# A change to a kernel

A Trainium2 kernel in raw Bass. Each change is traced through the code before it is run; then its result is given, and at the end why.

## The inputs

The reference program's inputs, by name, type and shape:

~~~text
L0_attn_hidden_states: float32 [2, 1024, 256]
L0_attn_Wx: float32 [128, 256]
L0_attn_bx: float32 [128]
L0_attn_Wz: float32 [512, 256]
L0_attn_bz: float32 [512]
L0_attn_conv_w: float32 [512, 1, 4]
L0_attn_conv_b: float32 [512]
L0_attn_WB: float32 [128, 256]
L0_attn_WC: float32 [512, 256]
L0_attn_Wdt_down: float32 [128, 256]
L0_attn_Wdt: float32 [512, 128]
L0_attn_bdt: float32 [512]
L0_attn_A_log: float32 [512, 16]
L0_attn_D: float32 [512]
L0_attn_Wout: float32 [256, 512]
L0_attn_bout: float32 [256]
L0_ffn_gate_kernel: float32 [256, 8]
L0_ffn_w0_kernel: float32 [8, 256, 512]
L0_ffn_w1_kernel: float32 [8, 256, 512]
L0_ffn_wo_kernel: float32 [8, 512, 256]
L0_c: float32 [2, 256]
L0_wmod: float32 [256, 1536]
~~~

## The kernel

This version passes the check below. Parts that the changes do not touch are left out, as marked.

~~~python
from contextlib import ExitStack
import numpy as np
import concourse.bass as bass
from concourse import mybir
F32 = mybir.dt.float32
BF16 = mybir.dt.bfloat16
U32 = mybir.dt.uint32
I32 = mybir.dt.int32
ALU = mybir.AluOpType
ACT = mybir.ActivationFunctionType
AX = mybir.AxisListType
P = 128
NB = 2
L = 1024
DM = 256
DIN = 512
# ... lines 17 to 19 left out
NE = 8
MLP = 512
T = NB * L
NT = T // P
NTB = L // P
KD = DM // P
CH = DIN // P
HF = 512
BLK = P // DS
NG = NB * CH
# ... lines 30 to 35 left out
RC = 4
NS = (2 * T - NE) // P + NE
EPS = 1e-5
XW = DM + 5
BX, CB, BDT, DD, BZ, CW, AL = 0, CH, 2 * CH, 3 * CH, 4 * CH, 5 * CH, 5 * CH + CH * DC
# ... lines 41 to 48 stand in the diff
        def sb(name, shape, dt=F32):
# ... lines 50 to 56 stand in the diff
        PS = ctx.enter_context(nc.psum_tensor("PS", [P, 8, HF], F32))
        x_tok = sb("x_tok", [P, NT, DM])
        hT = sb("hT", [P, KD, T])
        uT = sb("uT", [P, NB * CH, L])
        col = sb("col", [P, NCOL])
# ... lines 62 to 66 left out
        ident = sb("ident", [P, P])
        iota8 = sb("iota8", [P, NE])
        iota_s = sb("iota_s", [P, NS])
        tri_f = sb("tri_f", [P, P])
        zrow = sb("zrow", [P, ZS * XW])
        since = sb("since", [P, 1])
        Dcol = sb("Dcol", [P, NB * CH])
        modc = sb("modc", [P, 6 * KD, NB])
        grow = sb("grow", [P, NB, 4, DM])
        row = sb("row", [P, DM])
# ... lines 77 to 85 stand in the diff
        btab = sb("btab", [P, NS])
        ptab = sb("ptab", [P, NS], U32)
        nhalf = sb("nhalf", [P, NT])
        stat = sb("stat", [P, NT, 6])
# ... lines 90 to 96 stand in the diff
            def take(n, dt=F32):
                words = n if dt is not BF16 else n // 2
                a = area[:, at[0]:at[0] + words]
                at[0] += words
                assert at[0] <= size, at[0]
                return a if dt is F32 else a.bitcast(dt)
            return take
        take = carve(Y, NB * CH * L)
# ... lines 105 to 116 left out
        take = carve(pool, POOL)
# ... lines 118 to 130 left out
        szT = Y[:, :].rearrange("p (g n) -> p g n", n=L)
        take = carve(pool, POOL)
# ... lines 133 to 135 left out
        du = take(2 * L).rearrange("p (r n) -> p r n", r=2)
        dbu = take(2 * L).rearrange("p (r n) -> p r n", r=2)
        hst = take(2 * L).rearrange("p (r n) -> p r n", r=2)
        prod = take(RC * L).rearrange("p (r n) -> p r n", r=RC)
        crep = hT[:, :, :].rearrange("p k n -> p (k n)").rearrange("p (r n) -> p r n", r=RC)
# ... lines 141 to 169 stand in the diff
        xgT = take(2 * KD * P).rearrange("p (r k n) -> p r k n", r=2, k=KD)
        sil = take(2 * MLP).rearrange("p (r n) -> p r n", r=2)
        inter = take(2 * MLP).rearrange("p (r n) -> p r n", r=2)
        intT = take(2 * MLP).rearrange("p (r k n) -> p r k n", r=2, k=KM)
        yo = take(2 * DM).rearrange("p (r n) -> p r n", r=2)
        gsel = take(2 * DM).rearrange("p (r n) -> p r n", r=2)
        x_in, small_in, w_in, sels_in = sem("x_in"), sem("small_in"), sem("w_in"), sem("sels_in")
        silu_c, c_wide, mod_mm, mod_step = sem("silu_c"), sem("c_wide"), sem("mod_mm"), sem("mod_step")
# ... lines 178 to 185 left out
        sp_abs, sp_exp, sp_w, sp_ln, sp_k, sp_sub, sp_min = (
            sem(n) for n in ("sp_abs", "sp_exp", "sp_w", "sp_ln", "sp_k", "sp_sub", "sp_min"))
        dt_free, delta_done, du_done = sem("dt_free"), sem("delta_done"), sem("du_done")
        B_hi, B_rest, B_mid, B_lo = (sem(n) for n in ("B_hi", "B_rest", "B_mid", "B_lo"))
        B_out, C_out = sem("B_out"), [sem("C_out0"), sem("C_out1")]
        a_over, b_over, c_over, passed = sem("a_over"), sem("b_over"), sem("c_over"), sem("passed")
        sel_done, stk_free = sem("sel_done"), sem("stk_free")
        stk_in, crep_in = [sem("stk_in0"), sem("stk_in1")], [sem(f"crep_in{h}") for h in range(RC)]
# ... lines 194 to 204 stand in the diff
        x2_out, noted, meta_done, gsel_done, yo_free, added = (sem(n) for n in ("x2_out", "noted", "meta_done", "gsel_done", "yo_free", "added"))
# ... lines 206 to 212 stand in the diff
        @block.sync
        def _(sp):
            sp.dma_start(x_tok[:, :, :], x_dram).then_inc(x_in, 16)
            sp.dma_start(cT_sb, cT.rearrange("(k p) n -> p k n", p=P)).then_inc(small_in, 16)
            sp.dma_start(wmod_sb, wmod.rearrange("(k p) n -> p k n", p=P)).then_inc(small_in, 16)
            sp.dma_start(ident[:, :], consts[:, 0:P]).then_inc(small_in, 16)
            sp.dma_start(iota8[:, :], consts[:, CI8:CI8 + NE]).then_inc(small_in, 16)
# ... lines 220 to 229 left out
            for dst, src in ((wdd_sb, wdd), (wB_sb, wB), (wC_sb, wC), (wz_sb[:, :, :], wz),
                             (wout_sb[:, :, :], wout), (gate_sb[:, :, :], gate)):
                sp.dma_start(dst, src.rearrange("(k p) n -> p k n", p=P)).then_inc(w_in, 16)
            sp.dma_start(wdt_sb, wdt).then_inc(w_in, 16)
            sp.dma_start(row[:, :], rows).then_inc(w_in, 16)
            sp.wait_ge(acol_turned, 1)
            sp.dma_start(A_dram.rearrange("(n k) s -> n (k s)", k=BLK), aturn).then_inc(acol_out, 16)
            sp.dma_start(state_rows[0:PARTS * 32, :], sels.rearrange("p (j m) -> p j m", j=4)[:, :, 0:BLK]).then_inc(sels_in, 16)
# ... lines 238 to 246 stand in the diff
            sp.sem_inc(B_out, 16)
            sp.wait_ge(mod_step, 9)
            with sp.Fori(0, NB) as b:
                def C_to_dram(c):
                    sp.wait_ge(C_copied, b * CH + (c + 2))
                    sp.dma_start(C_dram[bass.ds(b * DIN + c * P, P), :], C_st[:, c % 2, :]).then_inc(C_out[c % 2], 16)
# ... lines 253 to 261 left out
                sp.dma_start(B_dram[bass.ds(b * DXB, P), :, :], B_parts).then_inc(B_out, 16)
                for c in range(CH):
# ... lines 264 to 271 stand in the diff
                             B_dram[bass.ds((g2 * 2 + r) * 32, 32), :, :].rearrange("i a n -> a i n")).then_inc(stk_in[r], 16)
            def C_of(g2, last):
                for r in range(2):
                    for k in range(DS):
                        sp.wait_ge(prod_done, g2 * (2 * DS) + (r * DS + k + 1))
# ... lines 277 to 282 stand in the diff
            B_of(0, 0)
            with sp.Fori(0, NG // 2 - 1) as g2:
                C_of(g2, False)
            C_of(NG // 2 - 1, True)
            sp.wait_ge(b_over, 4)
# ... lines 288 to 313 stand in the diff
            pe.transpose(PS[0:DIN // BLK, 7, 0:P], col[:, AL:NCOL], ident[:, :]).then_inc(acol_mm, 1)
# ... lines 315 to 445 left out
            with pe.Fori(0, NG // 2 - 1) as g2:
                blocks_of(g2, False)
# ... lines 448 to 476 stand in the diff
                pe.wait_ge(xT_done, s2 * 2 + (r + 1))
                for k in range(KD):
                    m = pe.transpose(PS[:, 0, P * k:P * k + P], xg[:, r, P * k:P * k + P], ident[:, :])
# ... lines 480 to 497 left out
            def outward(s2, r):
# ... lines 499 to 501 left out
                for k in range(KM):
# ... lines 503 to 509 stand in the diff
            pe.sem_inc(inter_done, 2)
            pe.sem_inc(iT_done, 1)
            pe.sem_inc(yo_done, 2)
# ... lines 513 to 531 left out
        def _(act):
# ... lines 533 to 615 left out
            def skip(g2, r):
                chunk = uT[:, bass.ds(g2 * 2 + r, 1), :]
# ... lines 618 to 627 left out
            with act.Fori(1, NG // 2) as g2:
                decays_of(g2, False)
# ... lines 630 to 643 stand in the diff
                act.wait_ge(h01_mm, s2 * 2 + (r + 1))
                act.activation(xgT[:, r], PS[:, 0, 0:DM].rearrange("p (k n) -> p k n", k=KD),
                               ACT.Copy).then_inc(xT_done, 1)
            def silu_h(s2, r):
# ... lines 648 to 654 stand in the diff
            silu_h(0, 0)
            with act.Fori(0, SPAIRS) as s2:
# ... lines 657 to 663 left out
        def _(dve):
# ... lines 665 to 712 left out
            with dve.Fori(0, NB) as b:
                for j in range(2):
                    dve.wait_ge(turned, b * 2 + (j + 1))
                    for t in range(4):
                        at = b * NTB + (4 * j + t)
# ... lines 718 to 720 left out
            with dve.Fori(0, NB) as b:
# ... lines 722 to 728 left out
                def delta_of(c):
# ... lines 730 to 735 left out
                    chunk = delta[:, bass.ds(b * CH + c, 1), :]
# ... lines 737 to 762 left out
                delta_of(2)
# ... lines 764 to 769 stand in the diff
                n = r * DS + k
# ... lines 771 to 774 left out
                dve.tensor_tensor(dbu[:, k % 2, :], pair(4), du[:, r, :], ALU.mult).then_inc(dbu_done, 1)
            def scan(g2, r, k):
# ... lines 777 to 780 left out
                dve.tensor_tensor_scan(hst[:, k % 2, :], pair(2 * (k % 2)), dbu[:, k % 2, :], 0.0,
                                       ALU.mult, ALU.add).then_inc(scan_done, 1)
            with dve.Fori(0, NG // 2) as g2:
                for r in range(2):
# ... lines 785 to 787 left out
                        scan(g2, r, k - 1)
# ... lines 789 to 916 stand in the diff
                dve.wait_ge(h01_mm, s2 * 2 + (r + 3))
                dve.wait_ge(iT_mm, s2 * 2 + (r + 1))
                dve.tensor_tensor(inter[:, r, :], sil[:, r, :], PS[:, 3 + 2 * r, :], ALU.mult).then_inc(inter_done, 1)
            def take_inter(s2, r):
                dve.wait_ge(iT_mm, s2 * 2 + (r + 3))
                dve.wait_ge(oe_mm, s2 * 2 + (r + 1))
                dve.tensor_copy(intT[:, r].rearrange("p k n -> p (k n)"), PS[:, 1, :]).then_inc(iT_done, 1)
            def noted_of(s2, r):
                slot = bass.ds(s2 * 2 + r, 1)
# ... lines 926 to 932 left out
            def leave(s2, r):
                slot = bass.ds(s2 * 2 + r, 1)
                dve.wait_ge(meta_done, s2 * 8 + 4 * (r + 1))
                dve.wait_ge(yo_done, s2 * 2 + (r + 1))
                dve.scalar_tensor_tensor(gsel[:, r, :], grow[:, 1, 1, :], btab[:, slot], grow[:, 0, 1, :],
                                         ALU.mult, ALU.add).then_inc(gsel_done, 1)
                dve.wait_ge(gsel_done, s2 * 2 + (r + 1))
                dve.wait_ge(oe_mm, s2 * 2 + (r + 3))
# ... lines 941 to 949 stand in the diff
            noted_of(0, 1)
            gate_h(0, 0)
            with dve.Fori(0, SPAIRS) as s2:
# ... lines 953 to 967 left out
        def _(gp):
# ... lines 969 to 976 left out
            def times_u(g2, r):
                gp.tensor_tensor(du[:, r:r + 1, :], delta[:, bass.ds(g2 * 2 + r, 1), :], uT[:, bass.ds(g2 * 2 + r, 1), :],
                                 ALU.mult).then_inc(du_done, 1)
            def weigh(g2, r, k):
                n = r * DS + k
                gp.wait_ge(scan_done, g2 * (2 * DS) + (n + 3))
# ... lines 983 to 1022 stand in the diff
                gp.wait_ge(yo_done, 2 + slot + 1)
                if slot:
                    gp.wait_ge(added, 16 * slot)
                    gp.sem_inc(yo_free, 1)
                gp.indirect_dma_start(out=out, out_offset=bass.IndirectOffsetOnAxis(ap=ptab[:, slot:slot + 1], axis=0),
                                      in_=yo[:, slot % 2, :], in_offset=None, bounds_check=T - 1, oob_is_err=False,
                                      compute_op=ALU.add).then_inc(added, 16)
            gp.wait_ge(added, 16 * NS)
def kernel(**inputs):
# ... lines 1032 to 1036 left out
    at = {k.replace("attn_", ""): v for k, v in a.items()}
# ... lines 1038 to 1066 left out
    for name, v in arrays.items():
        v = _np.ascontiguousarray(v)
        feeds[f"in_{name}"] = v
        args.append(nc.dram_tensor(f"in_{name}", v.shape, _mybir.dt.from_np(v.dtype), kind="ExternalInput").ap())
    args.append(nc.dram_tensor("out", (T, DM), _mybir.dt.float32, kind="ExternalOutput").ap())
# ... lines 1072 to 1074 left out
~~~

## The check

Each version is built for the chip and then run in the instruction-level simulator with its race detector on. The run must end, and the outputs must be finite and agree with the reference within bounds. A version can fail by a data race, a semaphore race, a deadlock, NaN or inf, wrong values, a read of memory that it has not written, or a refusal by the build. The simulator fills memory that was never written with NaN and refuses most reads of bytes that still belong to an earlier tile.

## Change 1, to the kernel above

~~~diff
--- before.py
+++ after.py
@@ -41,8 +41,12 @@
 NCOL = AL + DIN // BLK
 CI8, CIS, CYW, CTRI = P, P + NE, P + NE + NS, P + NE + NS + 2 * P - BLK
 SPAIRS = (NS - 3) // 2
-ZS = 3
-assert NS % 2 and NS % ZS == 0
+XR = NE * T + 8 * P
+ZS = 4
+NZ = XR // (ZS * P)
+NQ = 4
+TQ = NT // NQ
+assert NS % 2 and XR % (ZS * P) == 0 and NZ >= NG * 4
 def adaln_mamba_moe(nc, x, cols, rows, consts, sels, cT, wmod, wx, wz, wB, wC, wdd, wdt, wout, gate, w0, w1, wo, out):
     ctx = ExitStack()
     with ctx:
@@ -50,7 +54,7 @@
             return ctx.enter_context(nc.sbuf_tensor(name, shape, dt))
         def sem(name):
             return ctx.enter_context(nc.semaphore(name))
-        xs_dram = nc.dram_tensor("expert_in_scratch", (NS * P, XW), F32, kind="Internal").ap()
+        xs_dram = nc.dram_tensor("expert_in_scratch", (XR, XW), F32, kind="Internal").ap()
         B_dram = nc.dram_tensor("B_parts_scratch", (NB * DXB, PARTS, L), BF16, kind="Internal").ap()
         A_dram = nc.dram_tensor("A_scratch", (DIN, DS), F32, kind="Internal").ap()
         C_dram = nc.dram_tensor("C_scratch", (NB * DIN, L), F32, kind="Internal").ap()
@@ -77,9 +81,11 @@
         gate_sb = sb("gate_sb", [P, KD, NE])
         wz_sb = sb("wz_sb", [P, KD, DIN])
         wout_sb = sb("wout_sb", [P, CH, DM])
+        wout0 = sb("wout0", [P, CH, DM])
         w12 = sb("w12", [P, 4, NT])
         posu = sb("posu", [P, 2, NT], U32)
         etab = sb("etab", [P, NS], I32)
+        rtab = sb("rtab", [P, NS], I32)
         ef = sb("ef", [P, NS])
         wsel = sb("wsel", [P, NS])
         wtab = sb("wtab", [P, NS])
@@ -90,7 +96,7 @@
         mv = sb("mv", [P, NT, 2])
         rstd = sb("rstd", [P, NT])
         Y = sb("Y", [P, NB * CH * L])
-        POOL = 20 * 1024
+        POOL = 2 * NE * KD * MLP + NT * XW
         pool = sb("pool", [P, POOL])
         def carve(area, size):
             at = [0]
@@ -141,29 +147,31 @@
         take = carve(pool, POOL)
         w0_sb = take(NE * KD * MLP).rearrange("p (e k n) -> p e k n", e=NE, k=KD)
         w1_sb = take(NE * KD * MLP).rearrange("p (e k n) -> p e k n", e=NE, k=KD)
-        v_st = take(2 * DIN).rearrange("p (r k n) -> p r k n", r=2, k=CH)
-        x2n = take(2 * DM).rearrange("p (r n) -> p r n", r=2)
-        x2m = take(2 * DM).rearrange("p (r n) -> p r n", r=2)
+        h2row = take(NT * XW).rearrange("p (t n) -> p t n", t=NT)
+        take = carve(hT[:, :, :].rearrange("p k n -> p (k n)"), KD * T)
+        x2n = take(TQ * DM).rearrange("p (r n) -> p r n", r=TQ)
         h2s = take(2 * KD * P).rearrange("p (r k n) -> p r k n", r=2, k=KD)
         top8 = take(NT * 8).rearrange("p (t n) -> p t n", t=NT)
-        idxf = take(NT * 8).rearrange("p (t n) -> p t n", t=NT)
         i8 = take(NT * 8, U32).rearrange("p (t n) -> p t n", t=NT)
+        idx2 = take(NT * 2).rearrange("p (q i t) -> p q i t", q=NQ, i=2)
         lgt = take(NT * NE).rearrange("p (t n) -> p t n", t=NT)
-        oh = take(2 * NT * NE).rearrange("p (r t n) -> p r t n", r=2, t=NT)
-        take = carve(Y, NB * CH * L)
-        ohs = take(NT * NE, BF16)
+        oh = take(2 * NT * NE).rearrange("p (q i t n) -> p q i t n", q=NQ, i=2, t=TQ)
+        ohp = take(2 * NT * NE).rearrange("p (q i t n) -> p q i t n", q=NQ, i=2, t=TQ)
+        ohs = take(NT * NE, BF16).rearrange("p (t n) -> p t n", t=NT)
+        sums = take(NQ * NE, BF16).rearrange("p (q n) -> p q n", q=NQ)
+        gsum = take(NQ * NE).rearrange("p (q n) -> p q n", q=NQ)
         tri = take(P, BF16)
         ones = take(P, BF16)
-        tots = take(NT * NE).rearrange("p (t n) -> p t n", t=NT)
-        pre = take((NT + 1) * NE).rearrange("p (t n) -> p t n", t=NT + 1)
+        onef = take(NE)
+        e_rows = take(NE)
+        place = take(NT * NE).rearrange("p (t n) -> p t n", t=NT)
+        posf = take(2 * NT).rearrange("p (q i t) -> p q i t", q=NQ, i=2)
         cnt = take(NE)
         cnti = take(NE, I32)
-        off = take(NE + 1)
-        offr = take(NE)
-        place = take(NT * NE).rearrange("p (t n) -> p t n", t=NT)
-        ohp = take(2 * NT * NE).rearrange("p (r t n) -> p r t n", r=2, t=NT)
-        posf = take(2 * NT).rearrange("p (r t) -> p r t", r=2)
-        h2row = uT[:, :, :].rearrange("p c n -> p (c n)")[:, 0:NT * XW].rearrange("p (t n) -> p t n", t=NT)
+        off = take(NE)
+        fall = take(NE)
+        reach = take((NE - 1) * NS).rearrange("p (j s) -> p j s", s=NS)
+        rf = take(NS)
         wo_sb = Y[:, :].rearrange("p (e k n) -> p e k n", e=NE, k=KM)
         take = carve(uT[:, :, :].rearrange("p c n -> p (c n)"), NB * CH * L)
         xg = take(2 * XW).rearrange("p (r n) -> p r n", r=2)
@@ -194,11 +202,13 @@
         brep_mm, exp_done, dbu_done, ud_done = sem("brep_mm"), sem("exp_done"), sem("dbu_done"), sem("ud_done")
         scan_done, prod_done, ysum_done, yev_done = sem("scan_done"), sem("prod_done"), sem("ysum_done"), sem("yev_done")
         d_done, zero_rows, xs_zeroed, z_mm, sz_done = (sem(n) for n in ("d_done", "zero_rows", "xs_zeroed", "z_mm", "sz_done"))
-        v_done, o_mm, x2_step, aggr2_done, rstd2_done = (
-            sem(n) for n in ("v_done", "o_mm", "x2_step", "aggr2_done", "rstd2_done"))
-        m_step, kept, h2_mm, h2_done, g_mm = (sem(n) for n in ("m_step", "kept", "h2_mm", "h2_done", "g_mm"))
-        route_step, count_mm, ex_done, max_done, index_done = (
-            sem(n) for n in ("route_step", "count_mm", "ex_done", "max_done", "index_done"))
+        folded, gated, bout_done = (sem(n) for n in ("folded", "gated", "bout_done"))
+        regated = sem("regated")
+        o_mm, x2_step, stat2_done, aggr2_done, rstd2_done, centred = (
+            sem(n) for n in ("o_mm", "x2_step", "stat2_done", "aggr2_done", "rstd2_done", "centred"))
+        h2_rows, h2_mm, h2_done, g_mm = (sem(n) for n in ("h2_rows", "h2_mm", "h2_done", "g_mm"))
+        route_step, gap_done, ex_done, max_done, index_done, picked, rank_mm, rank_read, count_mm = (
+            sem(n) for n in ("route_step", "gap_done", "ex_done", "max_done", "index_done", "picked", "rank_mm", "rank_read", "count_mm"))
         w01_in, wo_in, sent, xg_in = sem("w01_in"), sem("wo_in"), sem("sent"), [sem("xg_in0"), sem("xg_in1")]
         xT_mm, xT_done, h0_mm, h01_mm, sil_done, inter_done = (sem(n) for n in ("xT_mm", "xT_done", "h0_mm", "h01_mm", "sil_done", "inter_done"))
         iT_mm, iT_done, oe_mm, yo_done = (sem(n) for n in ("iT_mm", "iT_done", "oe_mm", "yo_done"))
@@ -206,7 +216,6 @@
         placed = sem("placed")
         def pair(bank):
             return PS[:, bank:bank + 2, :].rearrange("p a n -> p (a n)")
-        ROUTE = dict(gap=5, picked=8, weights=14)
         x_dram = x.rearrange("(t p) n -> p t n", p=P)
         out_dram = out.rearrange("(t p) n -> p t n", p=P)
         block = ctx.enter_context(nc.Block())
@@ -238,9 +247,6 @@
             sp.wait_ge(zero_rows, 4)
             sp.wait_ge(acol_out, 16)
             sp.dma_start(acol[:, :, :], A_dram.rearrange("(c p) s -> p c s", p=P)).then_inc(acol_in, 16)
-            for i in range(NS // ZS):
-                sp.dma_start(xs_dram[ZS * P * i:ZS * P * i + ZS * P, :].rearrange("(n p) c -> p n c", p=P),
-                             zrow[:, :].rearrange("p (n c) -> p n c", c=XW)).then_inc(xs_zeroed, 16)
             for r in range(2):
                 sp.sem_inc(C_out[r], 16)
                 sp.sem_inc(taps_in[r], 16)
@@ -264,8 +270,14 @@
                     C_to_dram(c)
             for landed, n in [(B_out, NB)] + [(o, NB * CH // 2) for o in C_out]:
                 sp.wait_ge(landed, 16 * (1 + n))
+            def zeros(i):
+                sp.dma_start(xs_dram[bass.ds(i * (ZS * P), ZS * P), :].rearrange("(n p) c -> p n c", p=P),
+                             zrow[:, :].rearrange("p (n c) -> p n c", c=XW)).then_inc(xs_zeroed, 16)
             sp.wait_ge(a_over, 4)
             sp.sem_inc(stk_free, 1)
+            sp.wait_ge(zero_rows, 4)
+            for i in range(NG * 4, NZ):
+                zeros(i)
             sp.sem_inc(prod_done, RC)
             def B_of(g2, r):
                 sp.dma_start(stk[0:PARTS * 32, r, :],
@@ -277,6 +289,8 @@
                         sp.dma_start(crep[:, k % RC, :],
                                      C_dram.rearrange("(h s) n -> h s n", s=DS)[bass.ds((g2 * 2 + r) * HC, HC), k, :]
                                      .unsqueeze(1).broadcast_to([HC, DS, L])).then_inc(crep_in[k % RC], 16)
+                        if k % 4 == 2:
+                            zeros((g2 * 2 + r) * 4 + k // 4)
                         if k == DS // 2 and not (last and r == 1):
                             sp.wait_ge(stk_free, g2 * 2 + (r + 1))
                             B_of(g2 + r, 1 - r)
@@ -288,26 +302,30 @@
             for dst, src in ((w0_sb, w0), (w1_sb, w1)):
                 for e in range(NE):
                     sp.dma_start(dst[:, e], src[e].rearrange("(k p) n -> p k n", p=P)).then_inc(w01_in, 16)
-            sp.wait_ge(x2_step, 4 * NT)
-            for t in range(4):
-                sp.dma_start(out_dram[:, 4 * t:4 * t + 4, :], x_tok[:, 4 * t:4 * t + 4, :]).then_inc(x2_out, 16)
-            sp.wait_ge(c_over, 4)
+            for q in range(NQ):
+                tiles = slice(TQ * q, TQ * q + TQ)
+                sp.wait_ge(x2_step, TQ * q + TQ)
+                sp.dma_start(out_dram[:, tiles, :], x_tok[:, tiles, :]).then_inc(x2_out, 16)
+            sp.wait_ge(c_over, 3)
             for e in range(NE):
                 sp.dma_start(wo_sb[:, e], wo[e].rearrange("(k p) n -> p k n", p=P)).then_inc(wo_in, 16)
             sp.wait_ge(sent, 16 * 2 * NT)
-            def rows_in(slot, r):
-                sp.dma_start(xg[:, r, :], xs_dram[bass.ds(slot * P, P), :]).then_inc(xg_in[r], 16)
-            rows_in(0, 0)
-            rows_in(1, 1)
+            def row_of(slot):
+                return sp.value_load(rtab[0:1, bass.ds(slot, 1)], min_val=0, max_val=XR - P)
+            def rows_in(first, r):
+                sp.dma_start(xg[:, r, :], xs_dram[bass.ds(first, P), :]).then_inc(xg_in[r], 16)
+            rows_in(row_of(0), 0)
+            rows_in(row_of(1), 1)
             with sp.Fori(0, SPAIRS) as s2:
                 for r in range(2):
+                    first = row_of(s2 * 2 + (r + 2))
                     sp.wait_ge(xT_mm, s2 * 2 + (r + 1))
                     sp.sem_inc(passed, 1)
                     sp.wait_ge(meta_done, s2 * 8 + 4 * (r + 1))
-                    rows_in(s2 * 2 + (r + 2), r)
+                    rows_in(first, r)
             sp.wait_ge(xT_mm, NS - 2)
             sp.wait_ge(meta_done, 4 * (NS - 2))
-            rows_in(NS - 1, 0)
+            rows_in(row_of(NS - 1), 0)
         @block.tensor
         def _(pe):
             pe.wait_ge(small_in, 16 * 7)
@@ -448,29 +466,56 @@
             blocks_of(NG // 2 - 1, True)
             pe.drain().then_inc(b_over, 1)
             pe.wait_ge(b_over, 4)
-            with pe.Fori(0, NT // 2) as t:
-                for j in range(2):
-                    pe.wait_ge(v_done, t * 2 + (j + 1))
-                    for k in range(CH):
-                        m = pe.matmul(PS[:, j, 0:DM], v_st[:, j, k, :], wout_sb[:, k, :], start=k == 0, stop=k == CH - 1)
-                    m.then_inc(o_mm, 1)
-            pe.sem_inc(h2_done, 2)
-            with pe.Fori(0, NT // 2) as t:
-                for j in range(2):
-                    pe.wait_ge(m_step, t * 4 + (2 * j + 2))
-                    pe.wait_ge(h2_done, t * 2 + (j + 1))
-                    for k in range(KD):
-                        m = pe.transpose(PS[:, 2 + j, P * k:P * k + P], x2m[:, j, P * k:P * k + P], ident[:, :])
-                    m.then_inc(h2_mm, 1)
-                for j in range(2):
-                    pe.wait_ge(h2_done, t * 2 + (j + 3))
-                    for k in range(KD):
-                        m = pe.matmul(PS[:, 4, bass.ds(t * (2 * NE) + j * NE, NE)], h2s[:, j, k, :], gate_sb[:, k, :],
-                                      start=k == 0, stop=k == KD - 1)
-                    m.then_inc(g_mm, 1)
-            pe.wait_ge(route_step, ROUTE["picked"])
-            pe.matmul(PS[:, 6, 0:NT * NE], tri, ohs, start=True, stop=True)
-            pe.matmul(PS[:, 7, 0:NT * NE], ones, ohs, start=True, stop=True).then_inc(count_mm, 1)
+            pe.wait_ge(folded, 2)
+            def outward_y(t):
+                b, at = t // NTB, t % NTB * P
+                if t == NTB:
+                    pe.wait_ge(gated, CH * NB)
+                if t >= 4:
+                    pe.wait_ge(x2_step, t - 3)
+                for k in range(CH):
+                    m = pe.matmul(PS[:, t % 4, 0:DM], uT[:, b * CH + k, at:at + P], (wout0, wout_sb)[b][:, k, :],
+                                  start=k == 0, stop=k == CH - 1)
+                m.then_inc(o_mm, 1)
+            def turn_h2(t):
+                pe.wait_ge(h2_rows, t + 1)
+                if t >= 2:
+                    pe.wait_ge(h2_done, t - 1)
+                for k in range(KD):
+                    m = pe.transpose(PS[:, 4 + t % 2, P * k:P * k + P], h2row[:, t, P * k:P * k + P], ident[:, :])
+                m.then_inc(h2_mm, 1)
+            def logits(t):
+                q, i = t // TQ, t % TQ
+                pe.wait_ge(h2_done, t + 1)
+                if q >= 2 and i == 0:
+                    pe.wait_ge(rank_read, q - 1)
+                for k in range(KD):
+                    m = pe.matmul(PS[:, 6 + q % 2, NE * i:NE * i + NE], h2s[:, t % 2, k, :], gate_sb[:, k, :],
+                                  start=k == 0, stop=k == KD - 1)
+                m.then_inc(g_mm, 1)
+            def ranks(q):
+                pe.wait_ge(picked, q + 1)
+                for i in range(TQ + (q == NQ - 1)):
+                    to = PS[:, 6 + q % 2, P + NE * i:P + NE * i + NE]
+                    parts = [(ones, ohs[:, TQ * q + j, :]) for j in range(i)]
+                    if q:
+                        parts.append((ones, sums[:, q, :]))
+                    if i < TQ:
+                        parts.append((tri, ohs[:, TQ * q + i, :]))
+                    for n, (w, rhs) in enumerate(parts):
+                        m = pe.matmul(to, w, rhs, start=n == 0, stop=n == len(parts) - 1)
+                m.then_inc(rank_mm, 1)
+            for stage in range(NQ + 3):
+                for i in range(TQ):
+                    if stage < NQ:
+                        outward_y(TQ * stage + i)
+                    if i == 1 and 0 <= stage - 3 < NQ:
+                        ranks(stage - 3)
+                    t = TQ * (stage - 1) + i
+                    if 0 <= t < NT:
+                        turn_h2(t)
+                    if 0 < t <= NT:
+                        logits(t - 1)
             pe.drain().then_inc(c_over, 1)
             def turn(s2, r):
                 pe.wait_ge(xg_in[r], s2 * 16 + 16)
@@ -503,7 +548,7 @@
                     m = pe.matmul(PS[:, 6 + r, 0:DM], intT[:, r, k, :],
                                   wo_sb[:, bass.ds(e, 1), k, :].rearrange("p e n -> p (e n)"), start=k == 0, stop=k == KM - 1)
                 m.then_inc(oe_mm, 1)
-            pe.wait_ge(c_over, 4)
+            pe.wait_ge(c_over, 3)
             pe.wait_ge(w01_in, 16 * 2 * NE)
             pe.wait_ge(wo_in, 16 * NE)
             pe.sem_inc(xT_done, 1)
@@ -630,14 +675,22 @@
             leave(NG // 2 - 1, 1)
             act.drain().then_inc(b_over, 1)
             act.wait_ge(b_over, 4)
-            act.sem_inc(g_mm, 2)
-            with act.Fori(0, NT // 2) as t:
-                for j in range(2):
-                    act.wait_ge(h2_mm, t * 2 + (j + 3))
-                    act.wait_ge(g_mm, t * 2 + (j + 1))
-                    act.activation(h2s[:, j], PS[:, 2 + j, 0:DM].rearrange("p (k n) -> p k n", k=KD), ACT.Copy).then_inc(h2_done, 1)
-            act.wait_ge(route_step, ROUTE["gap"])
-            act.activation(w12[:, 1, :], w12[:, 0, :], ACT.Exp).then_inc(ex_done, 1)
+            def take_h2(t):
+                act.wait_ge(h2_mm, t + 1)
+                if t >= 2:
+                    act.wait_ge(g_mm, t - 1)
+                act.activation(h2s[:, t % 2], PS[:, 4 + t % 2, 0:DM].rearrange("p (k n) -> p k n", k=KD), ACT.Copy).then_inc(h2_done, 1)
+            def gap_exp(q):
+                tiles = slice(TQ * q, TQ * q + TQ)
+                act.wait_ge(gap_done, q + 1)
+                act.activation(w12[:, 1, tiles], w12[:, 0, tiles], ACT.Exp).then_inc(ex_done, 1)
+            for q in range(NQ + 1):
+                for i in range(TQ):
+                    if q < NQ:
+                        take_h2(TQ * q + i)
+                    if i == 1 and q >= 2:
+                        gap_exp(q - 2)
+            gap_exp(NQ - 1)
             act.drain().then_inc(c_over, 1)
             def take_rows(s2, r):
                 act.wait_ge(xT_mm, s2 * 2 + (r + 1))
@@ -648,7 +701,7 @@
                 act.wait_ge(h0_mm, s2 * 2 + (r + 1))
                 act.wait_ge(inter_done, s2 * 2 + (r + 1))
                 act.activation(sil[:, r, :], PS[:, 2 + 2 * r, :], ACT.Silu).then_inc(sil_done, 1)
-            act.wait_ge(c_over, 4)
+            act.wait_ge(c_over, 3)
             act.sem_inc(h01_mm, 2)
             take_rows(0, 0)
             take_rows(0, 1)
@@ -764,6 +817,18 @@
                 delta_of(3)
             dve.wait_ge(col_done, NB)
             dve.tensor_scalar(negA[:, :, :], negA[:, :, :], -1.0, None, ALU.mult).then_inc(col_done, 1)
+            dve.wait_ge(w_in, 16 * 10)
+            dve.wait_ge(mod_step, 9)
+            ga = [grow[:, b, 0, :].unsqueeze(1) for b in range(NB)]
+            dve.tensor_tensor(wout0[:, :, :], wout_sb[:, :, :], ga[0].broadcast_to([P, CH, DM]), ALU.mult).then_inc(folded, 1)
+            dve.wait_ge(folded, 1)
+            dve.tensor_tensor(wout_sb[:, :, :], wout_sb[:, :, :], ga[1].broadcast_to([P, CH, DM]), ALU.mult).then_inc(folded, 1)
+            dve.wait_ge(folded, 2)
+            for b in range(NB):
+                mine = x_tok[:, NTB * b:NTB * b + NTB, :]
+                dve.tensor_tensor(grow[:, b, 0, :], grow[:, b, 0, :], row[:, :], ALU.mult).then_inc(bout_done, 1)
+                dve.wait_ge(bout_done, 2 * b + 1)
+                dve.tensor_tensor(mine, mine, ga[b].broadcast_to([P, NTB, DM]), ALU.add).then_inc(bout_done, 1)
             dve.drain().then_inc(a_over, 1)
             dve.wait_ge(a_over, 4)
             def drive(g2, r, k):
@@ -789,128 +854,143 @@
                     scan(g2, r, DS - 1)
             dve.drain().then_inc(b_over, 1)
             dve.wait_ge(b_over, 4)
-            y4 = uT[:, :, :].rearrange("p (b c) n -> p b c n", b=NB)
-            sz4 = szT.rearrange("p (b c) n -> p b c n", b=NB)
-            dve.sem_inc(o_mm, 2)
-            with dve.Fori(0, NB) as b:
-                def gated(t, j):
-                    def tokens(a):
-                        return a[:, bass.ds(b, 1), :, bass.ds(t * (2 * P) + j * P, P)].rearrange("p b c n -> p (b c) n")
-                    dve.wait_ge(o_mm, b * NTB + t * 2 + (j + 1))
-                    dve.tensor_tensor(v_st[:, j], tokens(y4), tokens(sz4), ALU.mult).then_inc(v_done, 1)
-                def attended(t, j, following):
-                    rows_j = x_tok[:, bass.ds(b * NTB + t * 2 + j, 1), :]
-                    at = b * (4 * NTB) + t * 8 + 4 * j
-                    dve.wait_ge(o_mm, b * NTB + t * 2 + (j + 3))
-                    dve.tensor_tensor(x2n[:, j, :], PS[:, j, 0:DM], row[:, :], ALU.add).then_inc(x2_step, 1)
-                    if following:
-                        gated(t + 1, j)
-                    dve.wait_ge(x2_step, at + 1)
-                    dve.tensor_tensor(x2n[:, j:j + 1, :], x2n[:, j:j + 1, :], grow[:, bass.ds(b, 1), 0, :], ALU.mult).then_inc(x2_step, 1)
-                    dve.wait_ge(x2_step, at + 2)
-                    dve.tensor_tensor(rows_j, rows_j, x2n[:, j:j + 1, :], ALU.add).then_inc(x2_step, 1)
-                    dve.wait_ge(x2_step, at + 3)
-                    dve.sem_inc(passed, 1)
-                    dve.bn_stats(stat[:, bass.ds(b * NTB + t * 2 + j, 1), :], rows_j).then_inc(x2_step, 1)
-                gated(0, 0)
-                gated(0, 1)
-                with dve.Fori(0, NTB // 2 - 1) as t:
-                    attended(t, 0, True)
-                    attended(t, 1, True)
-                attended(NTB // 2 - 1, 0, False)
-                attended(NTB // 2 - 1, 1, False)
-            dve.wait_ge(x2_step, 4 * NT)
-            for t in range(NT):
-                dve.bn_aggr(mv[:, t, :], stat[:, t, :]).then_inc(aggr2_done, 1)
-            dve.wait_ge(rstd2_done, 2)
-            dve.sem_inc(h2_mm, 2)
-            dve.sem_inc(kept, 2)
-            with dve.Fori(0, NB) as b:
-                with dve.Fori(0, NTB // 2) as t:
-                    for j in range(2):
-                        tile = b * NTB + t * 2 + j
-                        row_j = slice(j, j + 1)
-                        dve.scalar_tensor_tensor(x2n[:, row_j, :], x_tok[:, bass.ds(tile, 1), :], mv[:, bass.ds(tile, 1), 0],
-                                                 grow[:, bass.ds(b, 1), 2, :], ALU.subtract, ALU.mult).then_inc(m_step, 1)
-                        dve.wait_ge(m_step, b * (2 * NTB) + t * 4 + (2 * j + 1))
-                        dve.wait_ge(h2_mm, b * NTB + t * 2 + (j + 1))
-                        dve.wait_ge(kept, b * NTB + t * 2 + (j + 1))
-                        dve.scalar_tensor_tensor(x2m[:, row_j, :], x2n[:, row_j, :], rstd[:, bass.ds(tile, 1)],
-                                                 grow[:, bass.ds(b, 1), 3, :], ALU.mult, ALU.add).then_inc(m_step, 1)
+            last = NG - 1
+            dve.tensor_tensor(uT[:, last, :], uT[:, last, :], szT[:, last, :], ALU.mult).then_inc(gated, 1)
             route = [0]
             def step(ins):
                 ins.then_inc(route_step, 1)
                 route[0] += 1
             def settled():
                 dve.wait_ge(route_step, route[0])
-            dve.wait_ge(g_mm, 2 + NT)
-            step(dve.tensor_copy(lgt.rearrange("p t n -> p (t n)"), PS[:, 4, 0:NT * NE]))
             step(dve.tensor_copy(tri, tri_f[:, :]))
             step(dve.memset(ones, 1.0))
+            step(dve.memset(onef, 1.0))
+            step(dve.tensor_scalar(e_rows, iota8[:, :], float(T), None, ALU.mult))
+            def added_y(t):
+                dve.wait_ge(o_mm, t + 1)
+                dve.tensor_tensor(x_tok[:, t, :], PS[:, t % 4, 0:DM], x_tok[:, t, :], ALU.add).then_inc(x2_step, 1)
+            def measured(t):
+                dve.wait_ge(x2_step, t + 1)
+                dve.bn_stats(stat[:, t, :], x_tok[:, t, :]).then_inc(stat2_done, 1)
+            def gathered(t):
+                dve.wait_ge(stat2_done, t + 1)
+                dve.bn_aggr(mv[:, t, :], stat[:, t, :]).then_inc(aggr2_done, 1)
+            def centre(t):
+                if t >= TQ:
+                    dve.wait_ge(h2_rows, t - TQ + 1)
+                dve.wait_ge(aggr2_done, t + 1)
+                dve.scalar_tensor_tensor(x2n[:, t % TQ, :], x_tok[:, t, :], mv[:, t, 0:1], grow[:, t // NTB, 2, :],
+                                         ALU.subtract, ALU.mult).then_inc(centred, 1)
+            def h2_of(t):
+                dve.wait_ge(centred, t + 1)
+                dve.wait_ge(rstd2_done, 2 * (t // TQ) + 2)
+                dve.scalar_tensor_tensor(h2row[:, t, 0:DM], x2n[:, t % TQ, :], rstd[:, t:t + 1], grow[:, t // NTB, 3, :],
+                                         ALU.mult, ALU.add).then_inc(h2_rows, 1)
+            def pick(q):
+                tiles = slice(TQ * q, TQ * q + TQ)
+                dve.wait_ge(g_mm, TQ * q + TQ)
+                step(dve.tensor_copy(lgt[:, tiles, :].rearrange("p t n -> p (t n)"), PS[:, 6 + q % 2, 0:TQ * NE]))
+                settled()
+                for t in range(TQ * q, TQ * q + TQ):
+                    dve.max(top8[:, t, :], lgt[:, t, :]).then_inc(max_done, 1)
+                for t in range(TQ * q, TQ * q + TQ):
+                    dve.wait_ge(max_done, t + 1)
+                    dve.max_index(i8[:, t, :], top8[:, t, :], lgt[:, t, :]).then_inc(index_done, 1)
+                dve.tensor_tensor(w12[:, 0, tiles], top8[:, tiles, 1], top8[:, tiles, 0], ALU.subtract).then_inc(gap_done, 1)
+                dve.wait_ge(index_done, TQ * q + TQ)
+                step(dve.tensor_copy(idx2[:, q].rearrange("p i t -> p t i"), i8[:, tiles, 0:2]))
+                settled()
+                step(dve.tensor_tensor(oh[:, q], iota8[:, :].unsqueeze(1).unsqueeze(1).broadcast_to([P, 2, TQ, NE]),
+                                       idx2[:, q].unsqueeze(3).broadcast_to([P, 2, TQ, NE]), ALU.is_equal))
+                settled()
+                step(dve.tensor_tensor(ohs[:, tiles, :], oh[:, q, 0], oh[:, q, 1], ALU.add))
+                settled()
+                dve.sem_inc(picked, 1)
+                if q < NQ - 1:
+                    step(dve.tensor_reduce(gsum[:, q, :], ohs[:, tiles, :].rearrange("p t n -> p n t"), AX.X, ALU.add))
+                    settled()
+                    if q:
+                        step(dve.tensor_tensor(sums[:, q + 1, :], sums[:, q, :], gsum[:, q, :], ALU.add))
+                    else:
+                        step(dve.tensor_copy(sums[:, q + 1, :], gsum[:, q, :]))
+            def weights(q):
+                tiles = slice(TQ * q, TQ * q + TQ)
+                dve.wait_ge(ex_done, q + 1)
+                step(dve.tensor_scalar(w12[:, 2, tiles], w12[:, 1, tiles], 1.0, None, ALU.add))
+                step(dve.tensor_copy(h2row[:, tiles, DM + 2], idx2[:, q, 0, :]))
+                settled()
+                step(dve.reciprocal(w12[:, 2, tiles], w12[:, 2, tiles]))
+                settled()
+                step(dve.tensor_tensor(h2row[:, tiles, DM + 4], w12[:, 1, tiles], w12[:, 2, tiles], ALU.mult))
+                settled()
+                step(dve.tensor_tensor(h2row[:, tiles, DM + 3], w12[:, 2, tiles], h2row[:, tiles, DM + 4], ALU.subtract))
+            def place_of(q):
+                tiles = slice(TQ * q, TQ * q + TQ)
+                dve.wait_ge(rank_mm, q + 1)
+                step(dve.tensor_tensor(place[:, tiles, :], PS[:, 6 + q % 2, P:P + TQ * NE].rearrange("p (t n) -> p t n", n=NE),
+                                       e_rows.unsqueeze(1).broadcast_to([P, TQ, NE]), ALU.add))
+                settled()
+                dve.sem_inc(rank_read, 1)
+                step(dve.tensor_tensor(ohp[:, q], oh[:, q], place[:, tiles, :].unsqueeze(1).broadcast_to([P, 2, TQ, NE]), ALU.mult))
+                settled()
+                step(dve.tensor_reduce(posf[:, q], ohp[:, q], AX.X, ALU.add))
+                settled()
+                step(dve.tensor_copy(posu[:, :, tiles], posf[:, q]))
+                settled()
+                dve.sem_inc(placed, 1)
+            for stage in range(NQ + 3):
+                if stage < NQ:
+                    first = TQ * stage
+                    added_y(first)
+                    added_y(first + 1)
+                    measured(first)
+                    added_y(first + 2)
+                    measured(first + 1)
+                if 0 <= stage - 3 < NQ - 2:
+                    weights(stage - 3)
+                    place_of(stage - 3)
+                if stage < NQ:
+                    added_y(first + 3)
+                    measured(first + 2)
+                    gathered(first)
+                    measured(first + 3)
+                    for t in range(first + 1, first + TQ):
+                        gathered(t)
+                if 0 <= stage - 1 < NQ:
+                    first = TQ * (stage - 1)
+                    for t in range(first, first + TQ):
+                        centre(t)
+                    for t in range(first, first + TQ):
+                        h2_of(t)
+                if 0 <= stage - 2 < NQ:
+                    pick(stage - 2)
+                if stage >= NQ + 1:
+                    weights(stage - 3)
+                    place_of(stage - 3)
+            step(dve.tensor_copy(cnt, PS[:, 6 + (NQ - 1) % 2, P + TQ * NE:P + TQ * NE + NE]))
             settled()
-            for t in range(NT):
-                dve.max(top8[:, t, :], lgt[:, t, :]).then_inc(max_done, 1)
-            for t in range(NT):
-                dve.wait_ge(max_done, t + 1)
-                dve.max_index(i8[:, t, :], top8[:, t, :], lgt[:, t, :]).then_inc(index_done, 1)
-            dve.wait_ge(index_done, NT)
-            step(dve.tensor_copy(idxf, i8))
-            step(dve.tensor_tensor(w12[:, 0, :], top8[:, :, 1], top8[:, :, 0], ALU.subtract))
-            assert route[0] == ROUTE["gap"]
-            settled()
-            for i in range(2):
-                step(dve.tensor_tensor(oh[:, i], iota8[:, :].unsqueeze(1).broadcast_to([P, NT, NE]),
-                                       idxf[:, :, i:i + 1].broadcast_to([P, NT, NE]), ALU.is_equal))
-            settled()
-            step(dve.tensor_tensor(ohs, oh[:, 0].rearrange("p t n -> p (t n)"), oh[:, 1].rearrange("p t n -> p (t n)"), ALU.add))
-            assert route[0] == ROUTE["picked"]
-            dve.wait_ge(ex_done, 1)
-            step(dve.tensor_scalar(w12[:, 2, :], w12[:, 1, :], 1.0, None, ALU.add))
-            settled()
-            step(dve.reciprocal(w12[:, 2, :], w12[:, 2, :]))
-            settled()
-            step(dve.tensor_tensor(w12[:, 3, :], w12[:, 1, :], w12[:, 2, :], ALU.mult))
-            step(dve.tensor_copy(h2row[:, :, DM + 2], idxf[:, :, 0]))
-            settled()
-            step(dve.tensor_tensor(h2row[:, :, DM + 3], w12[:, 2, :], w12[:, 3, :], ALU.subtract))
-            step(dve.tensor_copy(h2row[:, :, DM + 4], w12[:, 3, :]))
-            assert route[0] == ROUTE["weights"]
-            dve.wait_ge(count_mm, 1)
-            step(dve.tensor_copy(tots.rearrange("p t n -> p (t n)"), PS[:, 7, 0:NT * NE]))
-            step(dve.memset(pre[:, 0, :], 0.0))
-            for t in range(NT):
-                settled()
-                step(dve.tensor_tensor(pre[:, t + 1, :], pre[:, t, :], tots[:, t, :], ALU.add))
-            settled()
-            step(dve.tensor_scalar(cnti, pre[:, NT, :], float(P - 1), None, ALU.add))
+            step(dve.tensor_scalar(cnti, cnt, float(P - 1), None, ALU.add))
             settled()
             step(dve.tensor_scalar(cnti, cnti, 7, None, ALU.arith_shift_right))
             settled()
             step(dve.tensor_copy(cnt, cnti))
-            step(dve.memset(off[:, 0:1], 0.0))
-            for e in range(NE - 1):
-                settled()
-                step(dve.tensor_tensor(off[:, e + 1:e + 2], off[:, e:e + 1], cnt[:, e:e + 1], ALU.add))
             settled()
-            step(dve.tensor_scalar(offr, off[:, 0:NE], float(P), None, ALU.mult))
-            step(dve.tensor_scalar(ef[:, :], iota_s[:, :], off[:, 1:2], None, ALU.is_ge))
-            step(dve.tensor_tensor(place, PS[:, 6, 0:NT * NE].rearrange("p (t n) -> p t n", n=NE), pre[:, 0:NT, :], ALU.add))
-            for e in range(2, NE):
-                settled()
-                step(dve.scalar_tensor_tensor(ef[:, :], iota_s[:, :], off[:, e:e + 1], ef[:, :], ALU.is_ge, ALU.add))
+            step(dve.tensor_tensor_scan(off, onef, cnt, 0.0, ALU.mult, ALU.add))
+            step(dve.tensor_scalar(fall, cnt, float(-P), float(T), ALU.mult, ALU.add))
+            settled()
+            step(dve.tensor_tensor(reach, iota_s[:, :].unsqueeze(1).broadcast_to([P, NE - 1, NS]),
+                                   off[:, 0:NE - 1].unsqueeze(2).broadcast_to([P, NE - 1, NS]), ALU.is_ge))
+            settled()
+            step(dve.tensor_reduce(ef[:, :], reach.rearrange("p j s -> p s j"), AX.X, ALU.add))
             settled()
             step(dve.tensor_copy(etab[:, :], ef[:, :]))
-            step(dve.tensor_tensor(place, place, offr.unsqueeze(1).broadcast_to([P, NT, NE]), ALU.add))
+            step(dve.tensor_tensor(reach, reach, fall[:, 0:NE - 1].unsqueeze(2).broadcast_to([P, NE - 1, NS]), ALU.mult))
             settled()
-            for i in range(2):
-                step(dve.tensor_tensor(ohp[:, i], oh[:, i], place, ALU.mult))
+            step(dve.tensor_reduce(rf, reach.rearrange("p j s -> p s j"), AX.X, ALU.add))
             settled()
-            for i in range(2):
-                step(dve.tensor_reduce(posf[:, i, :], ohp[:, i], AX.X, ALU.add))
+            step(dve.scalar_tensor_tensor(rf, iota_s[:, :], float(P), rf, ALU.mult, ALU.add))
             settled()
-            step(dve.tensor_copy(posu[:, :, :], posf))
-            settled()
-            dve.sem_inc(placed, 1)
+            step(dve.tensor_copy(rtab[:, :], rf))
             dve.drain().then_inc(c_over, 1)
             def gate_h(s2, r):
                 dve.wait_ge(sil_done, s2 * 2 + (r + 1))
@@ -941,9 +1021,9 @@
                 dve.wait_ge(yo_free, s2 * 2 + (r + 1))
                 dve.scalar_tensor_tensor(yo[:, r, :], PS[:, 6 + r, 0:DM], wtab[:, slot], gsel[:, r, :],
                                          ALU.mult, ALU.mult).then_inc(yo_done, 1)
-            dve.tensor_tensor(grow[:, 1, 1, :], grow[:, 1, 1, :], grow[:, 0, 1, :], ALU.subtract).then_inc(noted, 1)
-            dve.wait_ge(c_over, 4)
-            dve.wait_ge(noted, 3)
+            dve.tensor_tensor(grow[:, 1, 1, :], grow[:, 1, 1, :], grow[:, 0, 1, :], ALU.subtract).then_inc(regated, 1)
+            dve.wait_ge(c_over, 3)
+            dve.wait_ge(regated, 1)
             dve.sem_inc(iT_mm, 2)
             dve.sem_inc(oe_mm, 2)
             noted_of(0, 0)
@@ -983,40 +1063,51 @@
                 gp.wait_ge(crep_in[k % RC], g2 * (2 * DS // RC * 16) + (n // RC + 1) * 16)
                 gp.wait_ge(ysum_done, g2 * (2 * DS) + (n + 1))
                 gp.tensor_tensor(prod[:, k % RC, :], hst[:, k % 2, :], crep[:, k % RC, :], ALU.mult).then_inc(prod_done, 1)
-            def weighed_of(g2, last):
+            def gate_y(g2, r):
+                chunk = bass.ds(g2 * 2 + r, 1)
+                gp.wait_ge(yev_done, g2 * 2 + (r + 2))
+                gp.sem_inc(passed, 1)
+                gp.tensor_tensor(uT[:, chunk, :], uT[:, chunk, :], szT[:, chunk, :], ALU.mult).then_inc(gated, 1)
+            def weighed_of(g2, last, start):
                 for r in range(2):
                     for k in range(DS):
                         weigh(g2, r, k)
+                        if k == 2 * RC + 1 and not (start and r == 0):
+                            gate_y(g2 - (1 - r), 1 - r)
                         if k == RC and not (last and r == 1):
                             gp.wait_ge(dbu_done, g2 * (2 * DS) + (r * DS + 1))
                             times_u(g2 + r, 1 - r)
             gp.sem_inc(ysum_done, RC)
             times_u(0, 0)
-            with gp.Fori(0, NG // 2 - 1) as g2:
-                weighed_of(g2, False)
-            weighed_of(NG // 2 - 1, True)
+            weighed_of(0, False, True)
+            with gp.Fori(1, NG // 2 - 1) as g2:
+                weighed_of(g2, False, False)
+            weighed_of(NG // 2 - 1, True, False)
             gp.drain().then_inc(b_over, 1)
             gp.wait_ge(b_over, 4)
-            gp.wait_ge(aggr2_done, NT)
-            gp.tensor_scalar(rstd[:, :], mv[:, :, 1], EPS, None, ALU.add).then_inc(rstd2_done, 1)
-            gp.wait_ge(rstd2_done, 1)
-            gp.tensor_tensor(rstd[:, :], rstd[:, :], nhalf[:, :], ALU.pow).then_inc(rstd2_done, 1)
-            gp.memset(h2row[:, 0:NTB, DM + 1], 0.0).then_inc(noted, 1)
-            gp.memset(h2row[:, NTB:NT, DM + 1], 1.0)
+            gp.memset(h2row[:, 0:NTB, DM + 1], 0.0)
+            gp.memset(h2row[:, NTB:NT, DM + 1], 1.0).then_inc(noted, 1)
             gp.tensor_scalar(h2row[:, :, DM], iota_s[:, 0:NT], float(-P), since[:, :], ALU.mult, ALU.add).then_inc(noted, 1)
-            with gp.Fori(0, NT // 2) as t:
-                for j in range(2):
-                    gp.wait_ge(m_step, t * 4 + (2 * j + 2))
-                    gp.sem_inc(passed, 1)
-                    gp.tensor_copy(h2row[:, bass.ds(t * 2 + j, 1), 0:DM], x2m[:, j:j + 1, :]).then_inc(kept, 1)
-            gp.wait_ge(kept, 2 + NT)
-            gp.drain().then_inc(c_over, 1)
-            gp.wait_ge(placed, 1)
-            gp.wait_ge(xs_zeroed, 16 * NS // ZS)
-            for t in range(NT):
-                for i in range(2):
-                    gp.indirect_dma_start(out=xs_dram, out_offset=bass.IndirectOffsetOnAxis(ap=posu[:, i, t:t + 1], axis=0),
-                                          in_=h2row[:, t, :], in_offset=None).then_inc(sent, 16)
+            def rstd_of(q):
+                tiles = slice(TQ * q, TQ * q + TQ)
+                gp.wait_ge(aggr2_done, TQ * q + TQ)
+                gp.tensor_scalar(rstd[:, tiles], mv[:, tiles, 1], EPS, None, ALU.add).then_inc(rstd2_done, 1)
+                gp.wait_ge(rstd2_done, 2 * q + 1)
+                gp.tensor_tensor(rstd[:, tiles], rstd[:, tiles], nhalf[:, tiles], ALU.pow).then_inc(rstd2_done, 1)
+            def send(q):
+                gp.wait_ge(placed, q + 1)
+                for t in range(TQ * q, TQ * q + TQ):
+                    for i in range(2):
+                        gp.indirect_dma_start(out=xs_dram, out_offset=bass.IndirectOffsetOnAxis(ap=posu[:, i, t:t + 1], axis=0),
+                                              in_=h2row[:, t, :], in_offset=None).then_inc(sent, 16)
+            for q in range(NQ - 1):
+                rstd_of(q)
+            gp.wait_ge(noted, 2)
+            gp.wait_ge(xs_zeroed, 16 * NZ)
+            send(0)
+            rstd_of(NQ - 1)
+            for q in range(1, NQ):
+                send(q)
             gp.wait_ge(x2_out, 16 * 4)
             gp.sem_inc(yo_free, 2)
             for slot in range(NS):
~~~

### Trace

1. The diff, hunk by hunk.
 - Constants: `XR`, `ZS = 4`, `NZ`, `NQ = 4`, `TQ`. `xs_dram` grows to `XR` rows.
 - SBUF: new `wout0` and `rtab`; `POOL` becomes 20560 words.
 - Carves: `h2row` moves into the pool and the routing scratch into `hT`.
 - Semaphores: `folded`, `gated`, `bout_done`, `regated`, `stat2_done`, `centred`, `h2_rows`, `gap_done`, `picked`, `rank_mm`, `rank_read` are new; `ROUTE` goes.
 - sync: most of the zero DMAs move into `C_of`; `out_dram` is stored by quarter; `c_over` is awaited at 3; row bases are loaded from `rtab`.
 - tensor: `outward_y` (banks 0-3), `turn_h2` (4, 5), `logits` and `ranks` (6, 7) run in a staged loop.
 - scalar: `take_h2` and `gap_exp`.
 - vector: `wout` is scaled by the gate, then a staged loop, then the tables.
 - gpsimd: `gate_y`, `rstd_of`, and `send` per quarter.

2. Constants. T = 2048, NT = 16, TQ = 4, NG = 8, NS = 31 + 8 = 39, XW = 261. XR = 16384 + 1024 = 17408 = 34 * 512, so NZ = 34. `zeros(i)` covers 32 and 33 first, then `(g2 * 2 + r) * 4 + k // 4` at k = 2, 6, 10, 14 covers 0 to 31. The total 34 matches `gp.wait_ge(xs_zeroed, 16 * NZ)`. Closed.

3. Does SBUF still fit? Printed allocations in bytes per partition: `x_tok` 16384, `hT` 16384, `uT` 32768, `Y` 32768, pool 82240, `grow` 8192, `row` 1024, three 4096 weight buffers 12288, `zrow` 4176, and small ones about 4080. That is about 210300 against about 208 KiB (224 KiB less 16 KiB of scratch, as the Trainium skill's SBUF page gives it). Some small buffers are in omitted lines, so the exact total cannot be formed; the printed part fits, with about 2.5 KiB left. The carve of `hT` needs about 3.2 K words of 4096, so its assert holds.

4. `gate_y`. The gpsimd engine gates chunks 0 to 6: one in trip 0, then two in each of trips 1 to 3. Vector gates chunk 7 after `b_over`. `gated` reaches 8 = `CH * NB`, which the tensor engine awaits at t = 8; chunks 0 to 3 are covered by `b_over`. Is `szT` complete when `gate_y` reads it? z is made from `hT`, and `crep` overwrites `hT` after `a_over`, so z belongs before that barrier. The preset of `yev_done` is in omitted lines.

5. Row bases. `off` is the inclusive prefix of tile counts and `fall` is T - P * count. For a slot of expert e the sum is s * P + e * T - P * off[e-1], the right base. The highest possible slot reads 14336 + 22 * 128 up to 17280, inside 17408. Closed.

6. Tensor staged loop, stage 0. `stage - 1` is -1, so t runs -4 to -1, and only `outward_y(0..3)` are issued. `o_mm` reaches 4. No waits beyond `folded` apply, since t < 4.

 Vector at stage 0: `added_y(0..3)` wait `o_mm` 1 to 4 and pass. `measured` and `gathered` for tiles 0 to 3 follow, so `x2_step` = 4 and `aggr2_done` = 4. `0 <= stage - 1` is false, so neither `centre` nor `h2_of` runs. `h2_rows` is still 0.

7. Tensor, stage 1, i = 0. `outward_y(4)` waits `x2_step` >= 1, passes, and raises `o_mm` to 5. Then `t = TQ * (stage - 1) + i` = 0, so `turn_h2(0)` runs: `pe.wait_ge(h2_rows, t + 1)` needs `h2_rows` >= 1. The next instructions, `outward_y(5)` and later, stand behind this wait in the tensor engine's stream.

 Vector, stage 1, first = 4: `added_y(4)` waits `o_mm` 5 and passes. The next, `added_y(5)`, executes `dve.wait_ge(o_mm, t + 1)` with value 6. The only `h2_rows` increment is in `h2_of`, which stage 1 reaches only after `added_y(7)`, needing `o_mm` 8.

 Suspicion: does each engine wait for the other? Tensor holds at `h2_rows` >= 1 with `o_mm` = 5; vector holds at `o_mm` >= 6 with `h2_rows` = 0.

8. Can anything else release either wait?
 - `h2_rows` is a new name, so omitted unchanged lines cannot raise it; the only `then_inc(h2_rows, 1)` printed is in `h2_of`.
 - `o_mm` is raised by `m.then_inc(o_mm, 1)` in `outward_y`. The old preset `dve.sem_inc(o_mm, 2)` is removed and no other is added. The old tile counts, with that preset of 2, leave no room for a hidden increment.
 - Could the tensor engine pass the blocked wait? The Trainium skill's TensorE page keeps MATMULs in program order and pulls only LDWEIGHTS ahead; `outward_y(5)` is a matmul behind an unsatisfied wait, so its `o_mm` increment never comes.
 - gpsimd's `rstd_of(0)` completes on `aggr2_done` = 4, but that only feeds `h2_of`, which vector has not reached.
 The cycle stands on every schedule.

9. Is the pairing wrong at later stages too? At stage 3 tensor would run `turn_h2(8)` ahead of `ranks(0)`, while vector runs `place_of(0)` ahead of `h2_of(8)`. The same inversion appears, so the transposes run one stage too early for vector's order throughout.

10. Anything failing before that point? `wout0` is written from `wout_sb` before `wout_sb` is overwritten, with `dve.wait_ge(folded, 1)` between, and tensor waits `folded` 2. In the first quarter `x_tok` tile t is read and written in place after `bout_done` and the phase barriers. Vector's reads of banks 0 to 3 and tensor's rewrites are separated by `x2_step`. `c_over` has three incrementing drains (tensor, scalar, vector), so 3 is the right count. `ranks` and `logits` share a bank, but each group finishes before the next, and `picked` and `rank_read` separate vector's reads. No earlier race shows in the printed lines.

11. Weighing. The certain fault is the mutual wait between `turn_h2(0)` on tensor and `added_y(5)` on vector, met right after the scan phase and independent of timing. Possible lesser faults are the SBUF total with unseen buffers and the unseen `yev_done` preset; neither is shown. The forecast is that the run stops with tensor waiting on `h2_rows` and vector on `o_mm`: a deadlock.

Verdict before the run: it deadlocks (chance of passing: 3 in 100).

### Result

The version deadlocked.

~~~text
DeadlockException: Deadlock detected!
simulate(): machine quiescent with 58 timeline(s) still parked — deadlock:
  core 0 I-1609: parked on SemWait { wait: SyncWait { sync_type: semaphore, id: 189, ant_name: Some("h2_rows"), wait_mode: sem_ge_imm, wait_value: Some(1), wait_reg: None }, receive_overhead_ns: 29 }
  core 0 I-2973: parked on SemWait { wait: SyncWait { sync_type: semaphore, id: 190, ant_name: Some("h2_mm"), wait_mode: sem_ge_imm, wait_value: Some(1), wait_reg: None }, receive_overhead_ns: 8 }
[cut]
~~~

## Trying a fix

Step 7 found it: `I-1609` waits `h2_rows` 1 in `turn_h2(0)`; `I-2973` waits `h2_mm` 1, scalar's `take_h2(0)`. The message is cut. Tensor's transposes must lag two stages; scalar's `gap_exp(0)` must precede `take_h2(8)`, since `weights(0)` precedes vector's `h2_of(8)`.

~~~diff
--- before.py
+++ after.py
@@ -512,5 +512,5 @@
                     if i == 1 and 0 <= stage - 3 < NQ:
                         ranks(stage - 3)
-                    t = TQ * (stage - 1) + i
+                    t = TQ * (stage - 2) + i
                     if 0 <= t < NT:
                         turn_h2(t)
@@ -685,10 +685,9 @@
                 act.wait_ge(gap_done, q + 1)
                 act.activation(w12[:, 1, tiles], w12[:, 0, tiles], ACT.Exp).then_inc(ex_done, 1)
-            for q in range(NQ + 1):
+            for q in range(NQ):
                 for i in range(TQ):
-                    if q < NQ:
-                        take_h2(TQ * q + i)
-                    if i == 1 and q >= 2:
-                        gap_exp(q - 2)
+                    take_h2(TQ * q + i)
+                    if i == 1 and q >= 1:
+                        gap_exp(q - 1)
             gap_exp(NQ - 1)
             act.drain().then_inc(c_over, 1)
~~~

Tensor issues `outward_y(4..7)` before `turn_h2(0)`. `logits(3)` precedes `ranks(0)`, and `logits(8)` follows `outward_y(15)`, so `rank_read` can arrive. `gap_exp(0)` follows `take_h2(5)`, whose inputs vector supplies before `weights(0)`. Transposes end in stage 5, `logits(15)` and `ranks(3)` in stage 6, so every count is kept. What remains is a second fault in the unseen lines or in the routing tables; the recounted order makes a pass likelier. Chance of passing: 80 in 100.

The patched version passed the check.

The run confirms that both hunks together end the deadlock with right outputs; neither was run alone, nor the patched version on a chip. The patch cures the fault, and transposes and logits trail `outward_y` by one more quarter than the change had them. "must lag two stages" is false: tensor could instead issue all four `outward_y` of a stage and then `ranks` before any of that stage's transposes, with `turn_h2` left at `stage - 1` and scalar's order as patched. By the printed code that order meets every wait too; it was not run.

## Why change 1 failed

The rule comes from the code: a wait is met only if its increment is not queued behind something that the wait itself holds back. Before the change, separate phases kept these lines apart. The Trainium skill's hang guide lists unsatisfiable semaphore waits as a cause of hangs, so the same cycle would be expected to hang a chip too; not run there.

The trace in hindsight. Step 7 decided it, with step 8 excluding other increments. The printed part of the message shows tensor's wait for `h2_rows` and scalar's for `h2_mm`; vector's wait for `o_mm` 6 is not in it and follows from the code.

Step 9 holds as well: the patched version moves the transposes one stage later, and `ranks(0)` then comes ahead of `turn_h2(8)`. The trace did not reach scalar's order, where `take_h2(8)` and `take_h2(9)` stood ahead of the `gap_exp(0)` that vector's `weights(0)` awaits before `h2_of(8)`. That cycle was not run by itself.

Steps 3 and 4 left the SBUF total and the `yev_done` preset open on left-out lines; the failing version was built, and the patched version passes with those lines unchanged.

To carry over. When a phase is turned into a staged pipeline across engines, write out each engine's order inside one stage and check that no wait stands ahead of an instruction the producer of that wait needs first.
